# A change to a kernel

A Trainium2 kernel in raw Bass for eight cores. Each change is traced through the code before it is run; then its result is given, and at the end why.

## The inputs

From the reference program:

~~~python
kernel_name = 'mk_macaron_d1_jaxref_1024_b41fd2'
def setup_inputs(seed: int = 0):
    np.random.seed(seed)
    _w = jnp.asarray
    def _L0_attn_setup():
        import jax, jax.numpy as jnp
        import numpy as np
        D = 1024
        H = 16
        DH = D // H
        B, N = (4, 1024)
        key = jax.random.key(seed)
        k0, k1, k2 = jax.random.split(key, 3)
        x = jax.random.normal(k0, (B, N, D), jnp.float32)
        Wkqv = jax.random.normal(k1, (H, D, 2 * D + DH), jnp.float32) * 0.02
        bkqv = jnp.zeros((H, 2 * D + DH), jnp.float32)
        Wp = jax.random.normal(k2, (D, D), jnp.float32) * 0.02
        bp = jnp.zeros((D,), jnp.float32)
        return {'x': x, 'Wkqv': Wkqv, 'bkqv': bkqv, 'Wp': Wp, 'bp': bp}
    _L0_attn_in = _L0_attn_setup()
    def _L0_ffn_setup():
        import jax, jax.numpy as jnp
        import numpy as np
        DM = 1024
        NEXPERTS = 32
        EXPERTSETS = 4
        EXPERTSIZE = 32
        BATCH, SEQ = (4, 2048)
        key = jax.random.key(seed)
        k0, k1, k2, k3 = jax.random.split(key, 4)
        scale = 0.02
        x = jax.random.normal(k0, (BATCH, SEQ, DM), jnp.float32)
        controller = jax.random.normal(k1, (DM, NEXPERTS, EXPERTSETS), jnp.float32) * scale
        f1 = jax.random.normal(k2, (DM, NEXPERTS, EXPERTSETS, EXPERTSIZE), jnp.float32) * scale
        bias = jnp.zeros((NEXPERTS, EXPERTSETS, EXPERTSIZE), jnp.float32)
        f2 = jax.random.normal(k3, (NEXPERTS, EXPERTSETS, EXPERTSIZE, DM), jnp.float32) * scale
        return {'x': x, 'controller': controller, 'f1': f1, 'bias': bias, 'f2': f2}
    _L0_ffn_in = _L0_ffn_setup()
    _d = {
        "L0_attn_x": _L0_attn_in["x"],
        "L0_attn_Wkqv": _L0_attn_in["Wkqv"],
        "L0_attn_bkqv": _L0_attn_in["bkqv"],
        "L0_attn_Wp": _L0_attn_in["Wp"],
        "L0_attn_bp": _L0_attn_in["bp"],
        "L0_ffn_controller": _L0_ffn_in["controller"],
        "L0_ffn_f1": _L0_ffn_in["f1"],
        "L0_ffn_bias": _L0_ffn_in["bias"],
        "L0_ffn_f2": _L0_ffn_in["f2"],
    }
    _x0 = _d["L0_attn_x"]
    _d["L0_attn_x"] = jax.random.normal(jax.random.fold_in(jax.random.key(seed), 1), (8, 2048, 1024), dtype=_x0.dtype)
    del _x0
    return _d
~~~

## The kernel

This version passes the check below. Parts that the changes do not touch are left out, as marked.

~~~python
import contextlib
import numpy as np
import ml_dtypes
import concourse.bass as bass
import concourse.mybir as mybir
from concourse.bass_utils import run_bass_kernel_spmd
F32 = mybir.dt.float32
BF16 = mybir.dt.bfloat16
AF = mybir.ActivationFunctionType
ALU = mybir.AluOpType
AX = mybir.AxisListType.X
N_CORE = 8
T = 2048
D = 1024
H = 16
NESF = 4096
OF = 2112
NSTEP = 16 * H
ORDER = [3, 15, 0, 14, 1, 13, 2, 12, 4, 11, 5, 10, 6, 9, 7, 8]
def runs(first, n, longest):
    out = []
    for i in range(n):
        if out and (first + i) % 6 and out[-1][1] < longest:
            out[-1][1] += 1
        else:
            out.append([i, 1])
    return out
def banks_of(qb):
    return (qb + 4) // 4
def halves_of(k):
    return 1 if ORDER[k % 16] < 8 else 2
def ring_uses():
    uses, first = [], {}
    def add(kind, i, n):
        first[kind, i] = len(uses)
        uses.extend((kind, i, j) for j in range(n))
    for h in range(H):
        for ib in range(8):
            add("M", 8 * h + ib, 2)
            if h > 0 and ib < 2:
                add("T", 16 * h - 2 + ib, halves_of(16 * h - 2 + ib))
            if h > 0 and h % 2 == 0 and ib == 5:
                add("A", h // 2 - 1, 2)
        add("Q", h, 32)
        if h % 2 == 0:
            add("V", h // 2, 16)
        for p in range(16):
            k = 16 * h + p
            add("S", k, banks_of(ORDER[p]))
            if p >= 2:
                add("T", k - 2, halves_of(k - 2))
    add("T", NSTEP - 2, halves_of(NSTEP - 2))
    add("T", NSTEP - 1, halves_of(NSTEP - 1))
    add("A", H // 2 - 1, 2)
    return uses, first
USES, FIRST = ring_uses()
SCORES, PIECES, TURNED, TURNED_V = [0], [0], [0], [0]
for _k in range(NSTEP):
    _nb = banks_of(ORDER[_k % 16])
    SCORES.append(SCORES[-1] + _nb)
    PIECES.append(PIECES[-1] + len(runs(FIRST["S", _k], _nb, 2)))
    TURNED.append(TURNED[-1] + halves_of(_k))
    TURNED_V.append(TURNED_V[-1] + halves_of(_k) - 1)
def xa_use(f, late, n):
    return 32 * f + 16 * late + n
def landed(u):
    return 16 * (4 * (u // 32) + u % 16 // 4 + 1)
def stored(u):
    return 16 * (u // 4 - 3)
def _host_consts():
    bf = ml_dtypes.bfloat16
    p, t = np.arange(128)[:, None], np.arange(128)[None, :]
    ident = np.eye(128, dtype=bf)
    ident32 = np.eye(128, dtype=np.float32)
    mneg = np.where(t > p, np.float32(-1e30), np.float32(0.0)).astype(np.float32)
    tie = np.tile(np.linspace(0.0, 1e-6, 32, dtype=np.float32), (128, 1))
    gmask = (p // 32 == np.arange(4)[None, :]).astype(bf)
    pmask = (t // 32 == p % 4).astype(bf)
    spread = np.concatenate([(p == 32 * q + t // 4) for q in range(4)], axis=1).astype(bf)
    return ident, ident32, mneg, np.ascontiguousarray(tie), gmask, pmask, np.ascontiguousarray(spread)
def build_program():
    nc = bass.Bass("TRN2", target_bir_lowering=False,
                   detect_race_conditions=False)
    x_in = nc.dram_tensor("x", [T, D], F32, kind="ExternalInput").ap()
    wkqv = nc.dram_tensor("wkqv", [H, D, OF], F32, kind="ExternalInput").ap()
    wqT = nc.dram_tensor("wqT", [H, D, D], F32, kind="ExternalInput").ap()
    wkT = nc.dram_tensor("wkT", [H, D, D], F32, kind="ExternalInput").ap()
    wv = nc.dram_tensor("wv", [D, D], F32, kind="ExternalInput").ap()
    bkqv = nc.dram_tensor("bkqv", [H, OF], F32, kind="ExternalInput").ap()
    bv_r = nc.dram_tensor("bv_r", [1, D], F32, kind="ExternalInput").ap()
    bqT = nc.dram_tensor("bqT", [128, 8 * H], F32, kind="ExternalInput").ap()
    bkT = nc.dram_tensor("bkT", [128, 8 * H], F32, kind="ExternalInput").ap()
    wp = nc.dram_tensor("wp", [D, D], F32, kind="ExternalInput").ap()
    bp_r = nc.dram_tensor("bp_r", [1, D], F32, kind="ExternalInput").ap()
    ctrl = nc.dram_tensor("ctrl", [D, 128], F32, kind="ExternalInput").ap()
    f1 = nc.dram_tensor("f1", [16, 128, 2048], F32, kind="ExternalInput").ap()
    fbias_dc = nc.dram_tensor("fbias_c", [128, 32], F32, kind="ExternalInput").ap()
    f2 = nc.dram_tensor("f2", [NESF, D], F32, kind="ExternalInput").ap()
    c_ident = nc.dram_tensor("c_ident", [128, 128], BF16, kind="ExternalInput").ap()
    c_mneg = nc.dram_tensor("c_mneg", [128, 128], F32, kind="ExternalInput").ap()
    c_ident32 = nc.dram_tensor("c_ident32", [128, 128], F32, kind="ExternalInput").ap()
    c_tie = nc.dram_tensor("c_tie", [128, 32], F32, kind="ExternalInput").ap()
    c_gmask = nc.dram_tensor("c_gmask", [128, 4], BF16, kind="ExternalInput").ap()
    c_pmask = nc.dram_tensor("c_pmask", [128, 128], BF16, kind="ExternalInput").ap()
    c_spread = nc.dram_tensor("c_spread", [128, 512], BF16, kind="ExternalInput").ap()
    out = nc.dram_tensor("out", [T, D], F32, kind="ExternalOutput").ap()
    xs1 = nc.dram_tensor("xs1", [T, D], F32, kind="Internal").ap()
    xs2 = nc.dram_tensor("xs2", [T, D], F32, kind="Internal").ap()
    def block(t, n):
        return t[128 * n: 128 * (n + 1), :]
    stk = contextlib.ExitStack()
    with stk:
        def sem(name):
            return stk.enter_context(nc.semaphore(name))
# ... lines 115 to 142 left out
        p_tp = sem("p_tp")
        p_sa = sem("p_sa")
        p_lt = sem("p_lt")
        p_av = sem("p_av")
# ... lines 147 to 163 left out
        v_wc = sem("v_wc")
        v_v = sem("v_v")
        v_nm = sem("v_nm")
        v_o = sem("v_o")
        v_tp = sem("v_tp")
        a_own = sem("a_own")
        a_inv = sem("a_inv")
        a_e = sem("a_e")
# ... lines 172 to 177 left out
        a_ex = sem("a_ex")
        a_tp = sem("a_tp")
# ... lines 180 to 185 left out
        def sb(st, name, shape, dt, **k):
            return st.enter_context(nc.sbuf_tensor(name, shape, dt, **k))
        ident = sb(stk, "ident", [128, 128], BF16)
# ... lines 189 to 199 left out
        psB = pst.enter_context(nc.psum_tensor("psB", [128, 6144], BF16))
        pst.close()
        psF = stk.enter_context(nc.psum_tensor("psF", [128, 3072], F32))
        psT = pst.enter_context(nc.psum_tensor("psT", [128, 2048], BF16))
        pst.close()
        psO = stk.enter_context(nc.psum_tensor("psO", [128, 1024], F32))
        def bank(b, w=512, off=0):
            return psF[:, 512 * b + off: 512 * b + off + w]
        def pbank(b):
            return bank(b) if b < 6 else psO[:, 512 * (b - 6): 512 * (b - 5)]
        p1 = contextlib.ExitStack()
        X = sb(p1, "X", [128, 65536], BF16)
# ... lines 212 to 235 left out
        p2 = contextlib.ExitStack()
# ... lines 237 to 242 left out
        V_sb = sb(p2, "V_sb", [128, 2048], BF16)
        stg = sb(p2, "stg", [128, 2048], BF16)
        wv_sb = sb(p2, "wv_sb", [128, 8 * 130], BF16)
        c_sb = sb(p2, "c_sb", [128, H], F32)
        u_sb = sb(p2, "u_sb", [128, 16], F32)
        w_sb = sb(p2, "w_sb", [128, 16], F32)
        t_sb = sb(p2, "t_sb", [128, 32], F32)
        mxv = sb(p2, "mxv", [128, 16], F32)
        nmx = sb(p2, "nmx", [128, 8], F32)
        smx = sb(p2, "smx", [128, 16], F32)
        lsum = sb(p2, "lsum", [128, 8], F32)
        sb(p2, "fill1", [128, 376], F32)
        Q_sb = sb(p2, "Q_sb", [128, 16384], BF16)
        sa = sb(p2, "sa", [128, 16384], BF16)
        M_sb = sb(p2, "M_sb", [128, 8192], BF16)
        P_sb = [sb(p2, f"P_sb{i}", [128, 2048 if i % 2 else 1024], BF16) for i in range(4)]
        PT_sb = [sb(p2, f"PT_sb{i}", [128, 2048 if i % 2 else 1024], BF16) for i in range(4)]
        bqT_sb = sb(p2, "bqT_sb", [128, 8 * H], F32)
        bkT_sb = sb(p2, "bkT_sb", [128, 8 * H], F32)
        ones = sb(p2, "ones", [128, 128], F32)
        p2.close()
        rstk.close()
        def slot(u):
            return xa[:, 1024 * (u % 4): 1024 * (u % 4 + 1)]
        def f1_slot(k):
            t = f1s if k % 4 < 2 else xlb
            return t[:, 2048 * (k % 2): 2048 * (k % 2 + 1)]
        def f2_slot(i):
            return f2s[:, 4096 * (i % 2): 4096 * (i % 2 + 1)]
        X5 = X[:].rearrange("p (i c e g) -> p i c e g", i=4, c=8, e=128)
        def expert_out(s, n, dh):
            o = 16384 * (n // 4) + 2048 * (2 * (n % 4) + dh) + 512 * s
            return X[:, o: o + 512]
        def di_banks(f):
            return [0, 1, 2, 3] if f == 0 else [2, 3, 7]
        DI_V = [[1, 3, 5], [2, 5]]
        DI_A = [[c for c in range(8) if c not in v] for v in DI_V]
        def di_evacuated(f, r):
            n, c = r // 8, r % 8
            mine, sm = (DI_V, v_di) if c in DI_V[f] else (DI_A, a_di)
            before = 16 * len(mine[0]) if f == 1 else 0
            return sm, before + len(mine[f]) * n + mine[f].index(c) + 1
        def f2_evacuated(f, r):
            m = 64 * f + r // 2 + 1
            return (v_f2 if r % 2 else a_f2), m
        def ffn_sync(e, f, src, dst):
            def load(n):
                u = xa_use(f, 0, n)
                if n >= 4:
                    e.wait_ge(p_t, 2 * (16 * f + n - 3))
                    e.wait_ge(g_ca, 16 * f + n - 3)
                e.dma_start(slot(u), block(src, n)).then_inc(s_xa[u % 4], 16)
            for n in range(4):
                load(n)
            if f == 1:
                e.wait_ge(p_av, NSTEP)
            e.dma_start(ctrl_sb[:].rearrange("p (c n) -> p c n", c=8),
                        ctrl.rearrange("(c p) n -> p c n", p=128)).then_inc(s_ctl, 16)
# ... lines 301 to 320 left out
        def sync_program(e):
            e.dma_start(ident32[:], c_ident32).then_inc(s_const, 16)
            e.dma_start(ident[:], c_ident).then_inc(s_const, 16)
            e.dma_start(tie[:], c_tie).then_inc(s_const, 16)
            e.dma_start(gmask[:], c_gmask).then_inc(s_const, 16)
# ... lines 326 to 339 left out
        def ffn_pool(e, f):
            def load_f1(k):
                if k >= 4:
                    e.wait_ge(p_f1, 16 * f + k - 3)
                e.dma_start(f1_slot(k), f1[k]).then_inc(s_f1[k % 4], 16)
            def load_f2(i):
                s, dh = i // 2, i % 2
                if i >= 2:
                    e.wait_ge(p_f2, 128 * f + 16 * (i - 1))
                e.dma_start(f2_slot(i).rearrange("p (b d) -> p b d", b=8),
                            f2.rearrange("(s b p) d -> s p b d", s=4, b=8)[
                                s, :, :, 512 * dh: 512 * (dh + 1)]).then_inc(s_f2[i % 2], 16)
            if f == 0:
                e.memset(inner[:], 0.0).then_inc(g_z, 1)
            else:
                e.wait_ge(p_s, SCORES[NSTEP])
                e.dma_start(wp_sb[:].rearrange("p (c d) -> p c d", c=8),
                            wp.rearrange("(c p) d -> p c d", p=128)).then_inc(s_wp, 16)
            load_f1(0)
            load_f1(1)
            def norm(n):
                u = xa_use(f, 0, n)
                e.wait_ge(v_nmi, 16 * f + n + 1)
                if f == 1:
                    e.wait_ge(s_so[u % 4], stored(u))
                e.tensor_scalar(slot(u), slot(u), stat[:, 16 + n % 4: 17 + n % 4],
                                stat[:, 20 + n % 4: 21 + n % 4],
                                op0=ALU.mult, op1=ALU.add).then_inc(g_ap, 1)
            norm(0)
            for n in range(16):
# ... lines 370 to 394 left out
            def load(n):
                u = xa_use(f, 1, n)
                if n < 4:
                    e.wait_ge(p_f2, 128 * f + (112 if n < 2 else 128))
                else:
                    e.wait_ge(s_so[u % 4], stored(u - 4))
                e.dma_start(slot(u), block(src, n)).then_inc(s_xd[u % 4], 16)
            for n in range(4):
                load(n)
            for n in range(16):
                if f == 0:
# ... lines 406 to 408 left out
                    e.wait_ge(a_ap2, n + 1)
                    e.tensor_tensor(slot(u), slot(u), bp_row[:], ALU.add).then_inc(g_bp, 1)
                if 1 <= n and n + 3 < 16:
                    load(n + 3)
                if f == 0 and n == 7:
                    head_weights(e, 0)
        def head_weights(e, h):
            e.wait_ge(p_cb, 8)
            if h > 0:
                e.wait_ge(p_m, 16 * h)
            e.dma_start(wq_sb[:].rearrange("p (c i) -> p c i", c=8),
                        wqT[h].rearrange("(c p) i -> p c i", p=128)).then_inc(s_wqk, 16)
            e.dma_start(wk_sb[:].rearrange("p (c i) -> p c i", c=8),
                        wkT[h].rearrange("(c p) i -> p c i", p=128)).then_inc(s_wqk, 16)
# ... lines 423 to 426 left out
            def natural(col, h):
                nonlocal nn
                for c in range(8):
                    if nn >= 4:
                        e.wait_ge(v_nat, nn - 3)
                    e.dma_start(nat[nn % 4][:], wkqv[h, 128 * c: 128 * (c + 1),
                                                     col: col + 1024]).then_inc(s_nat[nn % 4], 16)
                    nn += 1
            def value_weights(g):
                if g > 0:
                    e.wait_ge(p_v, 16 * g)
                e.dma_start(wv_sb[:].rearrange("p (c n) -> p c n", c=8)[:, :, 0:128],
                            wv.rearrange("(c p) n -> p c n", p=128)[
                                :, :, 128 * g: 128 * (g + 1)]).then_inc(s_wv, 16)
            def key_row(h):
                if h > 0:
                    e.wait_ge(v_nat, nn)
                e.dma_start(bk_row[:], bkqv[h, 0:1024].partition_broadcast(128)
                            ).then_inc(s_bk, 16)
# ... lines 446 to 463 left out
        def ffn_pe(e, f):
            if f == 0:
                e.wait_ge(s_const, 128)
            else:
                e.wait_ge(a_ex, PIECES[NSTEP])
                e.wait_ge(v_o, NSTEP)
                e.wait_ge(a_sa, H)
                e.wait_ge(s_wp, 16)
            def project(n, cs=range(8)):
                if n > 0 and cs[0] == 0:
                    e.wait_ge(v_pa, n)
                for c in cs:
                    for dh in range(2):
                        i = e.matmul(bank(dh), sa[:, 1024 * n + 128 * c: 1024 * n + 128 * (c + 1)],
                                     wp_sb[:, 1024 * c + 512 * dh: 1024 * c + 512 * (dh + 1)],
                                     start=(c == 0), stop=(c == 7))
                if cs[-1] == 7:
                    i.then_inc(p_pj, 1)
            def tokens(n):
                m = 16 * f + n
                e.wait_ge(g_ap, m + 1)
                for hf in range(2):
                    if m > 0:
                        e.wait_ge(a_e, 2 * m - 1 + hf)
                    for q in range(4):
                        c = 4 * hf + q
                        i = e.transpose(bank(4 + hf, 128, 128 * q),
                                        slot(xa_use(f, 0, n))[:, 128 * c: 128 * (c + 1)],
                                        ident32[:])
                    i.then_inc(p_t, 1)
            def logits(t):
                m = 16 * f + 4 * t
                e.wait_ge(a_e, 2 * m + 8)
                if t == 0:
                    e.wait_ge(s_ctl, 16 * (f + 1))
                elif t > 0:
                    e.wait_ge(v_bd, m)
                for c in range(8):
                    i = e.matmul(pbank(6), ctrl_sb[:, 128 * c: 128 * (c + 1)],
                                 xlnT[:, 512 * c: 512 * (c + 1)],
                                 start=(c == 0), stop=(c == 7))
                i.then_inc(p_lg, 1)
            def choices(t):
                e.wait_ge(v_lg, 4 * f + t + 1)
                for q in range(4):
                    i = e.transpose(psT[:, 128 * q: 128 * (q + 1)],
                                    permT[:, 512 * t + 128 * q: 512 * t + 128 * (q + 1)], ident[:])
                i.then_inc(p_pt, 1)
            def dispatch(n):
# ... lines 513 to 516 left out
                for c in range(8):
# ... lines 518 to 520 left out
                    if r >= len(banks):
                        e.wait_ge(*di_evacuated(f, r - len(banks)))
                    e.matmul(pbank(banks[r % len(banks)]),
                             xlb[:, 1024 * (n % 4) + 128 * c: 1024 * (n % 4) + 128 * (c + 1)],
# ... lines 525 to 555 left out
            def select(s):
                for t in range(4):
                    m = 4 * s + t
                    if m >= 2:
                        e.wait_ge(v_sel, 16 * f + m - 1)
                    e.matmul(pbank(6 + m % 2), spread[:, 128 * s: 128 * (s + 1)],
                             permT[:, 512 * t: 512 * (t + 1)],
                             start=True, stop=True).then_inc(p_sel, 1)
            def second(s):
                e.wait_ge(a_in, 16 * f + 4 * s + 4)
                e.wait_ge(v_in, 16 * f + 4 * s + 4)
                for dh in range(2):
                    i2 = 2 * s + dh
                    e.wait_ge(s_f2[i2 % 2], 16 * (4 * f + i2 // 2 + 1))
                    for n in range(16):
                        r = 32 * s + 16 * dh + n
# ... lines 572 to 582 left out
                        i.then_inc(p_f2, 1)
            e.wait_ge(a_di, 16 * sum(len(a) for a in DI_A[:f + 1]))
            e.wait_ge(v_di, 16 * sum(len(v) for v in DI_V[:f + 1]))
            first(0)
            for s in range(4):
# ... lines 588 to 594 left out
            def turn_normed(n):
                e.wait_ge(a_ap2, n + 1)
                if n >= 2:
                    e.wait_ge(a_lt, n - 1)
                for c in range(8):
                    i = e.transpose(psT[:, 1024 * (n % 2) + 128 * c: 1024 * (n % 2) + 128 * (c + 1)],
                                    lnb[:, 1024 * (n % 2) + 128 * c: 1024 * (n % 2) + 128 * (c + 1)],
                                    ident[:])
                i.then_inc(p_lt, 1)
# ... lines 604 to 617 left out
        def ring_release(n):
            kind, i, j = USES[n]
            if kind == "M":
                return v_m, 2 * i + j + 1
            if kind == "Q":
                return a_q, 32 * i + j + 1
            if kind == "V":
                return v_v, 16 * i + j + 1
            if kind == "A":
                return a_sa, 2 * i + j + 1
            if kind == "T":
                return (a_tp, i + 1) if j == 0 else (v_tp, TURNED_V[i + 1])
            r = runs(FIRST["S", i], banks_of(ORDER[i % 16]), 2)
            piece = max(x for x in range(len(r)) if r[x][0] <= j)
            return a_ex, PIECES[i] + piece + 1
        def attn_pe(e):
            def take(n):
                if n >= 6:
                    e.wait_ge(*ring_release(n - 6))
                return n % 6
            def values(k):
                n = ORDER[k % 16] + 1
                c0 = 64 * ((k // 16) % 2)
                e.wait_ge(a_tp, k + 1)
                if TURNED_V[k + 1]:
                    e.wait_ge(v_tp, TURNED_V[k + 1])
                if k >= 2:
                    e.wait_ge(v_o, k - 1)
                for i2 in range(n):
                    i = e.matmul(psO[:, 512 * (k % 2): 512 * (k % 2) + 64],
                                 PT_sb[k % 4][:, 128 * i2: 128 * (i2 + 1)],
                                 V_sb[:, 128 * i2 + c0: 128 * i2 + c0 + 64],
                                 start=(i2 == 0), stop=(i2 == n - 1))
                i.then_inc(p_av, 1)
            def turn(k):
                n = ORDER[k % 16] + 1
                e.wait_ge(a_ex, PIECES[k + 1])
                for j in range(halves_of(k)):
                    b = take(FIRST["T", k] + j)
                    for i2 in range(8 * j, min(n, 8 * j + 8)):
                        o = 1024 * b + 128 * (i2 - 8 * j)
                        i = e.transpose(psB[:, o: o + 128],
                                        P_sb[k % 4][:, 128 * i2: 128 * (i2 + 1)], ident[:])
                    i.then_inc(p_tp, 1)
            def turn_outputs(g):
                e.wait_ge(v_o, 32 * (g + 1))
                for j in range(2):
                    b = take(FIRST["A", g] + j)
                    for q in range(8):
                        i = e.transpose(psB[:, 1024 * b + 128 * q: 1024 * b + 128 * (q + 1)],
                                        stg[:, 128 * (8 * j + q): 128 * (8 * j + q + 1)], ident[:])
                    i.then_inc(p_sa, 1)
            e.wait_ge(v_cb, 32)
# ... lines 671 to 677 left out
            for h in range(H):
                e.wait_ge(s_wqk, 32 * (h + 1))
                for ib in range(8):
                    for jh in range(2):
                        b = take(FIRST["M", 8 * h + ib] + jh)
                        for c in range(8):
                            i = e.matmul(bank(b),
                                         wq_sb[:, 1024 * c + 128 * ib: 1024 * c + 128 * (ib + 1)],
                                         wk_sb[:, 1024 * c + 512 * jh: 1024 * c + 512 * (jh + 1)],
                                         start=(c == 0), stop=(c == 7))
                        i.then_inc(p_m, 1)
                    if h > 0 and ib < 2:
                        turn(16 * h - 2 + ib)
                    if h > 0 and 1 <= ib <= 3:
                        values(16 * h - 4 + ib)
                    if h > 0 and h % 2 == 0 and ib == 5:
                        turn_outputs(h // 2 - 1)
                for ts in range(4):
                    for jb in range(8):
                        if ts == 0:
                            e.wait_ge(v_m, 16 * h + (15 if jb < 4 else 16))
                        b = take(FIRST["Q", h] + 8 * ts + jb)
                        for c in range(8):
                            i = e.matmul(bank(b),
# ... lines 702 to 716 left out
                for p in range(16):
# ... lines 718 to 723 left out
                    for i2 in range(banks_of(qb)):
                        kw = min(512, 128 * (qb + 1) - 512 * i2)
                        b = take(FIRST["S", k] + i2)
                        for c in range(8):
                            i = e.matmul(bank(b, kw),
                                         Q_sb[:, 2048 * c + 128 * qb: 2048 * c + 128 * (qb + 1)],
                                         ln2_fm[:, 2048 * c + 512 * i2: 2048 * c + 512 * i2 + kw],
                                         start=(c == 0), stop=(c == 7))
                        i.then_inc(p_s, 1)
                    if p >= 2:
                        turn(k - 2)
                    if p >= 3:
                        if p == 3 and h % 2 == 0:
                            e.wait_ge(v_v, 16 * (h // 2 + 1))
                        values(k - 3)
            turn(NSTEP - 2)
            values(NSTEP - 3)
            turn(NSTEP - 1)
            values(NSTEP - 2)
            values(NSTEP - 1)
            turn_outputs(H // 2 - 1)
        def pe_program(e):
            ffn_pe(e, 0)
            attn_pe(e)
            ffn_pe(e, 1)
        own = {"v": 0, "a": 0}
        def vstep(i):
            i.then_inc(v_own, 1)
            own["v"] += 1
            return own["v"]
        def moments(e, x, n, done):
            o, q = 12 * (n % 4), n % 4
            e.bn_stats(bnst[:, o: o + 6], x[:, 0:512])
            w = vstep(e.bn_stats(bnst[:, o + 6: o + 12], x[:, 512:1024]))
            e.wait_ge(v_own, w)
            w = vstep(e.bn_aggr(stat[:, 2 * q: 2 * q + 2], bnst[:, o: o + 12]))
            e.wait_ge(v_own, w)
            e.tensor_scalar_add(stat[:, 8 + q: 9 + q], stat[:, 2 * q + 1: 2 * q + 2],
                                1e-5).then_inc(done, 1)
        def shift(e, n, done):
            q = n % 4
            e.scalar_tensor_tensor(stat[:, 20 + q: 21 + q], stat[:, 2 * q: 2 * q + 1], -1.0,
                                   stat[:, 16 + q: 17 + q], ALU.mult, ALU.mult).then_inc(done, 1)
        def ffn_dve(e, f):
# ... lines 768 to 819 left out
            def inner_dve(s):
                if s >= 2:
                    e.wait_ge(p_f2, 128 * f + 32 * (s - 1))
                for k in range(4 * s, 4 * s + 4):
                    e.wait_ge(p_f1, 16 * f + k + 1)
                    for h in range(2):
                        for q in range(2, 4):
                            dst, src = inner_of(k, h, q)
                            i = e.tensor_scalar(dst, src, fb[32 * q: 32 * (q + 1),
                                                             2 * k + h: 2 * k + h + 1], 0.0,
                                                op0=ALU.add, op1=ALU.max)
                    i.then_inc(v_in, 1)
# ... lines 832 to 847 left out
            for n in range(16):
                u = xa_use(f, 1, n)
                e.wait_ge(s_xd[u % 4], landed(u))
                for dh in range(2):
                    xh = slot(u)[:, 512 * dh: 512 * (dh + 1)]
                    e.wait_ge(p_cb, 32 * f + 2 * n + dh + 1)
                    e.scalar_tensor_tensor(xh, bank(2 * (n % 3) + dh), 0.5, xh,
                                           ALU.mult, ALU.add).then_inc(v_cb, 1)
                if f == 0:
                    e.wait_ge(v_cb, 2 * n + 2)
# ... lines 858 to 864 left out
        def dispatched(e, f, n, c, copy):
            banks = di_banks(f)
            e.wait_ge(p_di, 128 * f + 8 * n + c + 1)
            return copy(X5[:, n // 4, c, :, 4 * (n % 4): 4 * (n % 4) + 4],
                        pbank(banks[(8 * n + c) % len(banks)]).rearrange("p (s g) -> p s g", g=4))
        def inner_of(k, h, q):
            ps = slice(32 * q, 32 * (q + 1))
            o = 4096 * ((k // 4) % 2) + 512 * (2 * (k % 4) + h)
            dst = inner[ps, o: o + 512].rearrange("p (i b e g) -> p i b e g", i=4, b=4, e=8)
            b = 512 * (4 + k % 2) + 256 * h
            src = psF[ps, b: b + 256].rearrange("p (i e b g) -> p i e b g", i=4, e=4, b=4)
            return dst[:, :, :, 4 * h + q, :], src[:, :, q, :, :]
        def attn_dve(e):
# ... lines 878 to 887 left out
            def natural(row, to, blocks=range(8)):
                nonlocal nn
                for c in blocks:
                    e.wait_ge(s_nat[nn % 4], 16 * (nn // 4 + 1))
                    e.scalar_tensor_tensor(nat[nn % 4][:], nat[nn % 4][:], 1.0 / 32.0, row[:],
                                           ALU.mult, ALU.mult,
                                           accum_out=to[:, c: c + 1]).then_inc(v_nat, 1)
                    nn += 1
            def query_bias(h, blocks=range(8)):
                e.wait_ge(s_bq, 16 * (h + 1))
                natural(bq_row, u_sb[:, 8 * (h % 2): 8 * (h % 2) + 8], blocks)
            def key_bias(h):
                e.wait_ge(s_bk, 16 * (h + 1))
                natural(bk_row, w_sb[:, 8 * (h % 2): 8 * (h % 2) + 8])
            def output(k):
                qb, h = ORDER[k % 16], k // 16
                np_ = PIECES[k + 1] - PIECES[k]
                if k % 32 == 0 and k > 0:
                    e.wait_ge(p_sa, 2 * (k // 32))
                e.wait_ge(a_ex, PIECES[k + 1])
                w = vstep(e.reduce_sum(lsum[:, k % 4: k % 4 + 1],
                                       smx[:, 4 * (k % 4): 4 * (k % 4) + np_], AX))
                e.wait_ge(v_own, w)
                w = vstep(e.reciprocal(lsum[:, 4 + k % 4: 5 + k % 4], lsum[:, k % 4: k % 4 + 1]))
                e.wait_ge(p_av, k + 1)
                e.wait_ge(v_own, w)
                e.tensor_scalar_mul(stg[:, 128 * qb + 64 * (h % 2): 128 * qb + 64 * (h % 2) + 64],
                                    psO[:, 512 * (k % 2): 512 * (k % 2) + 64],
                                    lsum[:, 4 + k % 4: 5 + k % 4]).then_inc(v_o, 1)
            def turned(k):
                n = ORDER[k % 16] + 1
                if n > 8:
                    e.wait_ge(p_tp, TURNED[k + 1])
                    if k >= 4:
                        e.wait_ge(p_av, k - 3)
                    b = (FIRST["T", k] + 1) % 6
                    e.tensor_copy(PT_sb[k % 4][:, 1024: 128 * n],
                                  psB[:, 1024 * b: 1024 * b + 128 * (n - 8)]).then_inc(v_tp, 1)
            e.wait_ge(p_c, 1)
            e.tensor_copy(c_sb[:], psO[:, 0:H]).then_inc(v_c, 1)
            for h in range(H):
                for ib in range(8):
                    for jh in range(2):
                        n = 2 * ib + jh
                        e.wait_ge(p_m, 16 * h + n + 1)
                        e.tensor_copy(M_sb[:, 1024 * ib + 512 * jh: 1024 * ib + 512 * (jh + 1)],
                                      bank((FIRST["M", 8 * h + ib] + jh) % 6)).then_inc(v_m, 1)
                    if h > 0 and ib < 2:
                        turned(16 * h - 2 + ib)
                    if h > 0 and 1 <= ib <= 3:
                        output(16 * h - 4 + ib)
                    query_bias(h, [ib])
                if h == 0:
                    key_bias(0)
                if h % 2 == 1 and h + 1 < H:
                    e.wait_ge(v_wc, h // 2 + 1)
                if h + 1 < H:
# ... lines 945 to 949 left out
                if h % 2 == 0:
                    for tb in range(16):
# ... lines 952 to 955 left out
                        e.tensor_tensor(V_sb[:, 128 * tb: 128 * (tb + 1)], bank(b, 128),
                                        bv_row[:, 64 * h: 64 * h + 128], ALU.add).then_inc(v_v, 1)
                    e.wait_ge(v_v, 16 * (h // 2 + 1))
                for p in range(16):
                    k = 16 * h + p
# ... lines 961 to 965 left out
                    if nb > 1:
                        e.wait_ge(p_s, SCORES[k] + nb - 1)
                    for i0, n in runs(FIRST["S", k], nb - 1, 8):
                        b = (FIRST["S", k] + i0) % 6
                        vstep(e.reduce_max(mxv[:, m0 + nv: m0 + nv + 1], bank(b, 512 * n), AX))
                        nv += 1
                    b = (FIRST["S", k] + nb - 1) % 6
                    e.wait_ge(p_s, SCORES[k] + nb)
                    w = vstep(e.tensor_tensor(bank(b, 128, kw - 128), bank(b, 128, kw - 128),
                                              mneg[:], ALU.add))
# ... lines 976 to 978 left out
                    e.wait_ge(v_own, w)
                    w = vstep(e.reduce_max(nmx[:, k % 4: k % 4 + 1], mxv[:, m0: m0 + nv], AX,
                                           negate=True))
                    t = t_sb[:, 2 * qb + h % 2: 2 * qb + h % 2 + 1]
                    e.wait_ge(v_own, w)
                    e.scalar_tensor_tensor(nmx[:, 4 + k % 4: 5 + k % 4], nmx[:, k % 4: k % 4 + 1],
                                           t, t, ALU.subtract, ALU.add).then_inc(v_nm, 1)
                    if p >= 2:
                        turned(k - 2)
                    if p >= 3:
                        output(k - 3)
            turned(NSTEP - 2)
            output(NSTEP - 3)
            turned(NSTEP - 1)
            output(NSTEP - 2)
            output(NSTEP - 1)
        def dve_program(e):
            e.wait_ge(s_const, 128)
            ffn_dve(e, 0)
            attn_dve(e)
            ffn_dve(e, 1)
        def astep(i):
            i.then_inc(a_own, 1)
            own["a"] += 1
            return own["a"]
        def deviation(e, n, done):
            q = n % 4
            w = astep(e.activation(stat[:, 12 + q: 13 + q], stat[:, 8 + q: 9 + q], AF.Ln))
            e.wait_ge(a_own, w)
            e.activation(stat[:, 16 + q: 17 + q], stat[:, 12 + q: 13 + q], AF.Exp,
                         scale=-0.5).then_inc(done, 1)
        def normed(e, dst, src, n):
            q = n % 4
            return e.activation(dst, src, AF.Identity, bias=stat[:, 20 + q: 21 + q],
                                scale=stat[:, 16 + q: 17 + q])
        def ffn_act(e, f):
            def copy(dst, src):
                return e.activation(dst, src, AF.Copy)
# ... lines 1017 to 1031 left out
            def inner_act(s):
                if s >= 2:
                    e.wait_ge(p_f2, 128 * f + 32 * (s - 1))
                for k in range(4 * s, 4 * s + 4):
                    e.wait_ge(p_f1, 16 * f + k + 1)
                    for h in range(2):
                        for q in range(2):
                            dst, src = inner_of(k, h, q)
                            i = e.activation(dst, src, AF.Relu,
                                             bias=fb[32 * q: 32 * (q + 1),
                                                     2 * k + h: 2 * k + h + 1])
                    i.then_inc(a_in, 1)
# ... lines 1044 to 1050 left out
            def turned_normed(n):
                e.wait_ge(p_lt, n + 1)
                copy(ln2_fm[:].rearrange("p (c t) -> p c t", c=8)[:, :, 128 * n: 128 * (n + 1)],
                     psT[:, 1024 * (n % 2): 1024 * (n % 2 + 1)].rearrange(
                         "p (c t) -> p c t", c=8)).then_inc(a_lt, 1)
# ... lines 1056 to 1068 left out
                turned_normed(15)
        def attn_act(e):
            def turned(k):
                n = min(8, ORDER[k % 16] + 1)
                e.wait_ge(p_tp, TURNED[k] + 1)
                if k >= 4:
                    e.wait_ge(p_av, k - 3)
                b = FIRST["T", k] % 6
                e.activation(PT_sb[k % 4][:, 0: 128 * n], psB[:, 1024 * b: 1024 * b + 128 * n],
                             AF.Copy).then_inc(a_tp, 1)
            def turned_outputs(g):
                for j in range(2):
                    b = (FIRST["A", g] + j) % 6
                    e.wait_ge(p_sa, 2 * g + j + 1)
                    e.activation(
                        sa[:].rearrange("p (i c q) -> p i c q", i=16, c=8)[:, 8 * j: 8 * j + 8, g, :],
                        psB[:, 1024 * b: 1024 * (b + 1)].rearrange("p (i q) -> p i q", i=8),
                        AF.Copy).then_inc(a_sa, 1)
            for h in range(H):
                if h > 0:
                    turned(16 * h - 2)
                    turned(16 * h - 1)
                    if h % 2 == 0:
                        turned_outputs(h // 2 - 1)
                e.wait_ge(v_nat, 8 if h == 0 else 16 * h + 16)
                for n in range(32):
                    ts, jb = n // 8, n % 8
                    e.wait_ge(p_q, 32 * h + n + 1)
                    e.activation(
                        Q_sb[:, 2048 * jb + 512 * ts: 2048 * jb + 512 * (ts + 1)],
                        bank((FIRST["Q", h] + n) % 6), AF.Identity,
                        bias=u_sb[:, 8 * (h % 2) + jb: 8 * (h % 2) + jb + 1],
                        scale=1.0 / 32.0).then_inc(a_q, 1)
                for p in range(16):
                    k = 16 * h + p
                    qb = ORDER[p]
                    W = 128 * (qb + 1)
                    nb = banks_of(qb)
                    if p >= 2:
                        turned(k - 2)
                    e.wait_ge(v_nm, k + 1)
                    if k >= 4:
                        e.wait_ge(p_tp, TURNED[k - 3])
                    for x, (i0, n) in enumerate(runs(FIRST["S", k], nb, 2)):
                        c0 = 512 * i0
                        c1 = min(W, 512 * (i0 + n))
                        e.activation(P_sb[k % 4][:, c0: c1],
                                     bank((FIRST["S", k] + i0) % 6, c1 - c0), AF.Exp,
                                     bias=nmx[:, 4 + k % 4: 5 + k % 4],
                                     accum_out=smx[:, 4 * (k % 4) + x: 4 * (k % 4) + x + 1]
                                     ).then_inc(a_ex, 1)
            turned(NSTEP - 2)
            turned(NSTEP - 1)
            turned_outputs(H // 2 - 1)
        def act_program(e):
            e.wait_ge(s_const, 128)
            ffn_act(e, 0)
            attn_act(e)
            ffn_act(e, 1)
        blk = stk.enter_context(nc.Block())
# ... lines 1129 to 1160 left out
    ident, ident32, mneg, tie, gmask, pmask, spread = _host_consts()
# ... lines 1162 to 1173 left out
~~~

## The check

Each version is built for the chip and then run in the instruction-level simulator with its race detector on. The run must end, and the outputs must be finite and agree with the reference within bounds. A version can fail by a data race, a semaphore race, a deadlock, NaN or inf, wrong values, a read of memory that it has not written, or a refusal by the build. The simulator fills memory that was never written with NaN and refuses most reads of bytes that still belong to an earlier tile.

## Change 1, to the kernel above

~~~diff
--- before.py
+++ after.py
@@ -27,8 +27,9 @@
     return out
 def banks_of(qb):
     return (qb + 4) // 4
-def halves_of(k):
-    return 1 if ORDER[k % 16] < 8 else 2
+def chunks_of(k):
+    n = ORDER[k % 16] + 1
+    return [(0, n)] if n <= 8 else [(0, 8), (8, n - 8)]
 def ring_uses():
     uses, first = [], {}
     def add(kind, i, n):
@@ -37,9 +38,7 @@
     for h in range(H):
         for ib in range(8):
             add("M", 8 * h + ib, 2)
-            if h > 0 and ib < 2:
-                add("T", 16 * h - 2 + ib, halves_of(16 * h - 2 + ib))
-            if h > 0 and h % 2 == 0 and ib == 5:
+            if h > 0 and h % 2 == 0 and ib == 7:
                 add("A", h // 2 - 1, 2)
         add("Q", h, 32)
         if h % 2 == 0:
@@ -47,20 +46,15 @@
         for p in range(16):
             k = 16 * h + p
             add("S", k, banks_of(ORDER[p]))
-            if p >= 2:
-                add("T", k - 2, halves_of(k - 2))
-    add("T", NSTEP - 2, halves_of(NSTEP - 2))
-    add("T", NSTEP - 1, halves_of(NSTEP - 1))
     add("A", H // 2 - 1, 2)
     return uses, first
 USES, FIRST = ring_uses()
-SCORES, PIECES, TURNED, TURNED_V = [0], [0], [0], [0]
+SCORES, PIECES, TURNED = [0], [0], [0]
 for _k in range(NSTEP):
     _nb = banks_of(ORDER[_k % 16])
     SCORES.append(SCORES[-1] + _nb)
     PIECES.append(PIECES[-1] + len(runs(FIRST["S", _k], _nb, 2)))
-    TURNED.append(TURNED[-1] + halves_of(_k))
-    TURNED_V.append(TURNED_V[-1] + halves_of(_k) - 1)
+    TURNED.append(TURNED[-1] + len(chunks_of(_k)))
 def xa_use(f, late, n):
     return 32 * f + 16 * late + n
 def landed(u):
@@ -165,7 +159,6 @@
         v_v = sem("v_v")
         v_nm = sem("v_nm")
         v_o = sem("v_o")
-        v_tp = sem("v_tp")
         a_own = sem("a_own")
         a_inv = sem("a_inv")
         a_e = sem("a_e")
@@ -249,9 +242,9 @@
         t_sb = sb(p2, "t_sb", [128, 32], F32)
         mxv = sb(p2, "mxv", [128, 16], F32)
         nmx = sb(p2, "nmx", [128, 8], F32)
-        smx = sb(p2, "smx", [128, 16], F32)
-        lsum = sb(p2, "lsum", [128, 8], F32)
-        sb(p2, "fill1", [128, 376], F32)
+        smx = sb(p2, "smx", [128, 32], F32)
+        lsum = sb(p2, "lsum", [128, 16], F32)
+        sb(p2, "fill1", [128, 352], F32)
         Q_sb = sb(p2, "Q_sb", [128, 16384], BF16)
         sa = sb(p2, "sa", [128, 16384], BF16)
         M_sb = sb(p2, "M_sb", [128, 8192], BF16)
@@ -625,40 +618,46 @@
                 return v_v, 16 * i + j + 1
             if kind == "A":
                 return a_sa, 2 * i + j + 1
-            if kind == "T":
-                return (a_tp, i + 1) if j == 0 else (v_tp, TURNED_V[i + 1])
             r = runs(FIRST["S", i], banks_of(ORDER[i % 16]), 2)
             piece = max(x for x in range(len(r)) if r[x][0] <= j)
             return a_ex, PIECES[i] + piece + 1
+        def piece_of(k, blk):
+            r = runs(FIRST["S", k], banks_of(ORDER[k % 16]), 2)
+            return PIECES[k] + 1 + max(x for x in range(len(r)) if r[x][0] <= blk // 4)
+        def turned_behind(k, i2):
+            n = len(chunks_of(k - 2))
+            if k % 2 == 0:
+                return range(n) if i2 == 0 else range(0)
+            return range(i2 - 1, min(i2, n)) if i2 else range(0)
         def attn_pe(e):
             def take(n):
                 if n >= 6:
                     e.wait_ge(*ring_release(n - 6))
                 return n % 6
             def values(k):
-                n = ORDER[k % 16] + 1
                 c0 = 64 * ((k // 16) % 2)
-                e.wait_ge(a_tp, k + 1)
-                if TURNED_V[k + 1]:
-                    e.wait_ge(v_tp, TURNED_V[k + 1])
-                if k >= 2:
-                    e.wait_ge(v_o, k - 1)
+                e.wait_ge(a_tp, TURNED[k + 2])
+                if k > 0:
+                    e.wait_ge(v_o, k)
+                for j in range(2):
+                    n = ORDER[(k + j) % 16] + 1
+                    for i2 in range(n):
+                        i = e.matmul(psO[:, 64 * j: 64 * (j + 1)],
+                                     PT_sb[(k + j) % 4][:, 128 * i2: 128 * (i2 + 1)],
+                                     V_sb[:, 128 * i2 + c0: 128 * i2 + c0 + 64],
+                                     start=(i2 == 0), stop=(i2 == n - 1))
+                i.then_inc(p_av, 2)
+            def turn(k, x):
+                first_, n = chunks_of(k)[x]
+                e.wait_ge(a_ex, piece_of(k, first_ + n - 1))
+                if k + x > 0:
+                    e.wait_ge(a_tp, TURNED[k] + x)
+                o = 1024
                 for i2 in range(n):
-                    i = e.matmul(psO[:, 512 * (k % 2): 512 * (k % 2) + 64],
-                                 PT_sb[k % 4][:, 128 * i2: 128 * (i2 + 1)],
-                                 V_sb[:, 128 * i2 + c0: 128 * i2 + c0 + 64],
-                                 start=(i2 == 0), stop=(i2 == n - 1))
-                i.then_inc(p_av, 1)
-            def turn(k):
-                n = ORDER[k % 16] + 1
-                e.wait_ge(a_ex, PIECES[k + 1])
-                for j in range(halves_of(k)):
-                    b = take(FIRST["T", k] + j)
-                    for i2 in range(8 * j, min(n, 8 * j + 8)):
-                        o = 1024 * b + 128 * (i2 - 8 * j)
-                        i = e.transpose(psB[:, o: o + 128],
-                                        P_sb[k % 4][:, 128 * i2: 128 * (i2 + 1)], ident[:])
-                    i.then_inc(p_tp, 1)
+                    i = e.transpose(psT[:, o + 128 * i2: o + 128 * (i2 + 1)],
+                                    P_sb[k % 4][:, 128 * (first_ + i2): 128 * (first_ + i2 + 1)],
+                                    ident[:])
+                i.then_inc(p_tp, 1)
             def turn_outputs(g):
                 e.wait_ge(v_o, 32 * (g + 1))
                 for j in range(2):
@@ -687,10 +686,13 @@
                                          start=(c == 0), stop=(c == 7))
                         i.then_inc(p_m, 1)
                     if h > 0 and ib < 2:
-                        turn(16 * h - 2 + ib)
-                    if h > 0 and 1 <= ib <= 3:
-                        values(16 * h - 4 + ib)
-                    if h > 0 and h % 2 == 0 and ib == 5:
+                        for x in range(len(chunks_of(16 * h - 2 + ib))):
+                            turn(16 * h - 2 + ib, x)
+                    if h > 0 and ib == 1:
+                        values(16 * h - 4)
+                    if h > 0 and ib == 4:
+                        values(16 * h - 2)
+                    if h > 0 and h % 2 == 0 and ib == 7:
                         turn_outputs(h // 2 - 1)
                 for ts in range(4):
                     for jb in range(8):
@@ -730,17 +732,18 @@
                                          ln2_fm[:, 2048 * c + 512 * i2: 2048 * c + 512 * i2 + kw],
                                          start=(c == 0), stop=(c == 7))
                         i.then_inc(p_s, 1)
-                    if p >= 2:
-                        turn(k - 2)
-                    if p >= 3:
-                        if p == 3 and h % 2 == 0:
-                            e.wait_ge(v_v, 16 * (h // 2 + 1))
-                        values(k - 3)
-            turn(NSTEP - 2)
-            values(NSTEP - 3)
-            turn(NSTEP - 1)
+                        if p >= 5 and p % 2 == 1 and i2 == 1:
+                            if p == 5 and h % 2 == 0:
+                                e.wait_ge(v_v, 16 * (h // 2 + 1))
+                            values(k - 5)
+                        if p >= 2:
+                            for x in turned_behind(k, i2):
+                                turn(k - 2, x)
+            for k in range(NSTEP - 2, NSTEP):
+                for x in range(len(chunks_of(k))):
+                    turn(k, x)
+            values(NSTEP - 4)
             values(NSTEP - 2)
-            values(NSTEP - 1)
             turn_outputs(H // 2 - 1)
         def pe_program(e):
             ffn_pe(e, 0)
@@ -899,30 +902,24 @@
             def key_bias(h):
                 e.wait_ge(s_bk, 16 * (h + 1))
                 natural(bk_row, w_sb[:, 8 * (h % 2): 8 * (h % 2) + 8])
-            def output(k):
-                qb, h = ORDER[k % 16], k // 16
-                np_ = PIECES[k + 1] - PIECES[k]
+            def outputs(k):
+                h = k // 16
                 if k % 32 == 0 and k > 0:
                     e.wait_ge(p_sa, 2 * (k // 32))
-                e.wait_ge(a_ex, PIECES[k + 1])
-                w = vstep(e.reduce_sum(lsum[:, k % 4: k % 4 + 1],
-                                       smx[:, 4 * (k % 4): 4 * (k % 4) + np_], AX))
+                e.wait_ge(a_ex, PIECES[k + 2])
+                for j in range(2):
+                    m = (k + j) % 8
+                    np_ = PIECES[k + j + 1] - PIECES[k + j]
+                    w = vstep(e.reduce_sum(lsum[:, m: m + 1], smx[:, 4 * m: 4 * m + np_], AX))
                 e.wait_ge(v_own, w)
-                w = vstep(e.reciprocal(lsum[:, 4 + k % 4: 5 + k % 4], lsum[:, k % 4: k % 4 + 1]))
-                e.wait_ge(p_av, k + 1)
+                m = k % 8
+                w = vstep(e.reciprocal(lsum[:, 8 + m: 10 + m], lsum[:, m: m + 2]))
+                e.wait_ge(p_av, k + 2)
                 e.wait_ge(v_own, w)
-                e.tensor_scalar_mul(stg[:, 128 * qb + 64 * (h % 2): 128 * qb + 64 * (h % 2) + 64],
-                                    psO[:, 512 * (k % 2): 512 * (k % 2) + 64],
-                                    lsum[:, 4 + k % 4: 5 + k % 4]).then_inc(v_o, 1)
-            def turned(k):
-                n = ORDER[k % 16] + 1
-                if n > 8:
-                    e.wait_ge(p_tp, TURNED[k + 1])
-                    if k >= 4:
-                        e.wait_ge(p_av, k - 3)
-                    b = (FIRST["T", k] + 1) % 6
-                    e.tensor_copy(PT_sb[k % 4][:, 1024: 128 * n],
-                                  psB[:, 1024 * b: 1024 * b + 128 * (n - 8)]).then_inc(v_tp, 1)
+                for j in range(2):
+                    c0 = 128 * ORDER[(k + j) % 16] + 64 * (h % 2)
+                    e.tensor_scalar_mul(stg[:, c0: c0 + 64], psO[:, 64 * j: 64 * (j + 1)],
+                                        lsum[:, 8 + m + j: 9 + m + j]).then_inc(v_o, 1)
             e.wait_ge(p_c, 1)
             e.tensor_copy(c_sb[:], psO[:, 0:H]).then_inc(v_c, 1)
             for h in range(H):
@@ -932,10 +929,10 @@
                         e.wait_ge(p_m, 16 * h + n + 1)
                         e.tensor_copy(M_sb[:, 1024 * ib + 512 * jh: 1024 * ib + 512 * (jh + 1)],
                                       bank((FIRST["M", 8 * h + ib] + jh) % 6)).then_inc(v_m, 1)
-                    if h > 0 and ib < 2:
-                        turned(16 * h - 2 + ib)
-                    if h > 0 and 1 <= ib <= 3:
-                        output(16 * h - 4 + ib)
+                    if h > 0 and ib == 2:
+                        outputs(16 * h - 4)
+                    if h > 0 and ib == 5:
+                        outputs(16 * h - 2)
                     query_bias(h, [ib])
                 if h == 0:
                     key_bias(0)
@@ -983,15 +980,10 @@
                     e.wait_ge(v_own, w)
                     e.scalar_tensor_tensor(nmx[:, 4 + k % 4: 5 + k % 4], nmx[:, k % 4: k % 4 + 1],
                                            t, t, ALU.subtract, ALU.add).then_inc(v_nm, 1)
-                    if p >= 2:
-                        turned(k - 2)
-                    if p >= 3:
-                        output(k - 3)
-            turned(NSTEP - 2)
-            output(NSTEP - 3)
-            turned(NSTEP - 1)
-            output(NSTEP - 2)
-            output(NSTEP - 1)
+                    if p >= 5 and p % 2 == 1:
+                        outputs(k - 5)
+            outputs(NSTEP - 4)
+            outputs(NSTEP - 2)
         def dve_program(e):
             e.wait_ge(s_const, 128)
             ffn_dve(e, 0)
@@ -1069,13 +1061,13 @@
                 turned_normed(15)
         def attn_act(e):
             def turned(k):
-                n = min(8, ORDER[k % 16] + 1)
-                e.wait_ge(p_tp, TURNED[k] + 1)
                 if k >= 4:
                     e.wait_ge(p_av, k - 3)
-                b = FIRST["T", k] % 6
-                e.activation(PT_sb[k % 4][:, 0: 128 * n], psB[:, 1024 * b: 1024 * b + 128 * n],
-                             AF.Copy).then_inc(a_tp, 1)
+                for x, (first_, n) in enumerate(chunks_of(k)):
+                    e.wait_ge(p_tp, TURNED[k] + x + 1)
+                    o = 1024
+                    e.activation(PT_sb[k % 4][:, 128 * first_: 128 * (first_ + n)],
+                                 psT[:, o: o + 128 * n], AF.Copy).then_inc(a_tp, 1)
             def turned_outputs(g):
                 for j in range(2):
                     b = (FIRST["A", g] + j) % 6
@@ -1115,7 +1107,7 @@
                         e.activation(P_sb[k % 4][:, c0: c1],
                                      bank((FIRST["S", k] + i0) % 6, c1 - c0), AF.Exp,
                                      bias=nmx[:, 4 + k % 4: 5 + k % 4],
-                                     accum_out=smx[:, 4 * (k % 4) + x: 4 * (k % 4) + x + 1]
+                                     accum_out=smx[:, 4 * (k % 8) + x: 4 * (k % 8) + x + 1]
                                      ).then_inc(a_ex, 1)
             turned(NSTEP - 2)
             turned(NSTEP - 1)
~~~

### Trace

1. Diff, hunk by hunk.
- `chunks_of` replaces `halves_of`: (first block, count) pairs.
- `ring_uses`: the "T" uses leave the six-bank ring; "A" moves from `ib == 5` to `ib == 7`.
- `TURNED` counts chunks; `TURNED_V` and `v_tp` go.
- `smx` 16→32, `lsum` 8→16, `fill1` 376→352.
- `ring_release` loses T; `piece_of` and `turned_behind` are new.
- `values(k)` does a pair into `psO[:, 0:128]`, `p_av` += 2; `turn(k, x)` writes `psT` from 1024, guarded by `a_tp`.
- PE schedule: turns between score banks, pairs at odd p ≥ 5, at ib 1 and 4, and at the tail.
- DVE: `outputs` does pairs, `turned` goes; ACT `turned` copies every chunk.
- Exp writes `smx` at `4 * (k % 8) + x`.

2. PSUM geometry. `psF`/`psB` take 12288 bytes, banks 0–5; `psO`/`psT` take 4096 bytes, banks 6–7. `psT[:, 1024:2048]` is bank 7 and `psO[:, 0:128]` is bank 6. Eight blocks of 128 BF16 end at column 2048, so a chunk fits. Turns and values are in different banks.

3. Does PE overwrite bank 7 while ACT copies it? `e.wait_ge(a_tp, TURNED[k] + x)` requires every earlier chunk copied, one increment per chunk. ACT waits `p_tp >= TURNED[k] + x + 1`. For k=1: TURNED[1]=1; chunk 0 needs a_tp 1, chunk 1 needs a_tp 2. Turn (0,0) skips it, but waits on `a_ex` of step 0, which ACT issues after `turned_normed(15)`, the previous printed ACT use of bank 7; ScalarE is strict FIFO. Closed by those waits.

4. Two groups share bank 6. Group j=1 starts with `start=(i2 == 0)`, clearing bits over the bank. Group j=0 has already issued its last matmul and needs no further accumulation. The Trainium skill's PSUM page says only bits are cleared, not data, and that matmuls complete in program order. The data of columns 0–63 stays. DVE reads only after `p_av >= k + 2`, raised on the last matmul, and the next pair waits `v_o >= k`, which the previous `outputs(k-2)` brings to exactly k. For k=0 the old `psO[:, 0:H]` read precedes the `v_m` increments that PE awaits for its Q matmuls. No collision.

5. Is `then_inc(p_av, 2)` accepted? The Trainium skill's overview lists increments of 1 for compute semaphores, without stating that the builder or simulator refuses another. This remains a small risk. Values themselves work: `turned(k)` waits k-3; for k=6 that is 3, met by the jump to 4; for k=7 it is 4, pair (2,3) done. Slot k%4 was last read by step k-4, which lies in that pair in both parities. The final value is 256 = NSTEP, as `ffn_sync` requires.

6. Are all chunks turned exactly once? Even p have qb 3,0,1,2,4,5,6,7: one chunk each, emitted at i2=0 two steps later. Odd p have qb 15,14,13,12,11,10,9,8: two chunks, emitted at i2=1 and 2 of the step p+2; those steps have 4 or 3 banks, so i2=2 exists. At i2=3, `range(2, 2)` is empty. Steps 14 and 15 are turned at ib 0 and 1 of the next head, or at the tail. `piece_of` takes the last block's bank, e.g. k=1 chunk 0: block 7, bank 1; the piece with that start covers it. Complete.

7. Deadlock in the steady state. Odd k, PE i2=1: `values(k-5)` needs a_tp TURNED[k-3] (ACT step k-2) and v_o k-5 (DVE step k-2, `outputs(k-7)`). Both depend only on earlier PE work. `turn(k-2, 1)` needs chunk 0 copied by ACT at step k, whose `p_av >= k-5` comes from `values(k-7)`. Even k: `turned(k-2)` needs the pair issued at step k-1. Ring with T gone: k=15 bank 2 looks back six uses to step 13, whose exp needs only older turns. The loop closes forward.

8. Head boundary, h=1. PE ib 1: turn 15, then `values(12)` with a_tp TURNED[14] and v_o 12, given by `outputs(10)` at p=15. DVE ib 2 `outputs(12)` waits p_av 14. PE ib 4 `values(14)` needs v_o 14 from that call; DVE ib 5 waits p_av 16. M uses at ib 0–2 look back to steps 13–15, whose exps need no later turn than step 13's. For h=2, ib 7: `turn_outputs(0)` needs v_o 32, given at ib 5; ring order is M then A in both `ring_uses` and PE. No cycle.

9. Tail: turned(255) needs p_av 252, from `values(250)` at p=15. Then values 252, 254, with `outputs` in the same order. `ffn_pe(1)` no longer obtains bank 7 from `v_o` (di_banks(1) includes 7), but `values(254)` already waited a_tp TURNED[256] on PE. Closed.

10. `smx`/`lsum` reuse. The exp of step k waits v_nm k+1. For k=8, DVE has by then run `outputs(0)` and `outputs(2)`; slot 0 was read, with its `v_own` wait. For k=13, `outputs(6)` was called at step 11, beyond step 5. Pieces: at most 4 banks with runs ≤2 and one wrap give ≤3, within 4 columns. `m` is even, so `m: m + 2` stays inside 8 and `8 + m: 10 + m` inside 16. The second reduce's `w` covers both. Size changes are +16+8−24 floats: zero.

11. Does `nmx[4 + k % 4]` lose its protection? Previously `output(k-4)` waited a_ex before step k wrote. Now at k=9 the last `outputs(2)` covers only step 3, while the slot's reader is step 5. But DVE first waits all scores of step 9, and PE issued `turn(7-1=6...)` at step 8 earlier, which waits a_ex of step 6, beyond 5. In general step k-1's turn covers step k-3. For p=0 and 1, turns in the prior head cover steps 12 and 13; for p=2 and 3, ib 0 and 1 cover 14 and 15. Closed by `e.wait_ge(a_ex, piece_of(...))` plus `p_s`.

12. `P_sb` reuse: exp waits `p_tp >= TURNED[k-3]`, so step k-4 is fully transposed. `V_sb`: the even-head rewrite follows `outputs(16h-2)` with p_av 16h, and the first new read at p=5 waits `v_v`. `stg`: `outputs(32)` waits p_sa 2, issued at ib 7 before. All ordered.

13. Left-out parts of `attn_pe`, `attn_dve` and `ffn_act` are not judged. Operands are legal: DVE reads one PSUM input, and ACT copies BF16 from PSUM to SBUF.

14. Weighing: no fault follows from the printed lines. The riskiest access is PE's write to single-buffered bank 7, closed by `e.wait_ge(a_tp, TURNED[k] + x)`; the residual doubt is the increment of 2 and unseen lines. The forecast is a pass.

Verdict before the run: it passes the check (chance of passing: 84 in 100).

### Result

The version passed the check. It also gave the right result on a Trainium2 chip.

## Why change 1 passed

A near version failed with a data race:

~~~text
PsumBankConflict: PSUM bank conflict (core 0): Activation READ(psT) and the earlier PE WRITE(psO) both use PSUM bank 6, partitions 0-31, and nothing orders them: the earlier instruction is PE instruction #2480 and engine Activation is only synchronized with PE instructions through #2466.
Prior Instruction I-4291 :  PE Matmult out=[dt.float32@psO_set:[[1024, 128], [1, 64]]] in=[dt.bfloat16@V_sb_set+384:[[2048, 128], [1, 64]], dt.bfloat16@PT_sb0_set+384:[[1024, 128], [1, 128]]] start_tensor_calc=False stop_tensor_calc=True tile_size=(128, 128) tile_position=(0, 0)  update:S[p_av]++1
[cut]
~~~

From that version to this one (the hunks that bear on the fault; 9 others are left out):

~~~diff
--- before.py
+++ after.py
@@ -30,12 +30,5 @@
 def chunks_of(k):
     n = ORDER[k % 16] + 1
-    if n <= 6:
-        return [(0, 0, n)]
-    out = [(1, 0, min(n, 8))]
-    if n > 8:
-        out.append((0, 8, min(n - 8, 6)))
-    if n > 14:
-        out.append((1, 14, n - 14))
-    return out
+    return [(0, n)] if n <= 8 else [(0, 8), (8, n - 8)]
 def ring_uses():
     uses, first = [], {}
@@ -63,9 +56,4 @@
     PIECES.append(PIECES[-1] + len(runs(FIRST["S", _k], _nb, 2)))
     TURNED.append(TURNED[-1] + len(chunks_of(_k)))
-_last = [0, 0]
-for _k in range(NSTEP):
-    for _s, _, _ in chunks_of(_k):
-        SLOT_FREE.append(_last[_s])
-        _last[_s] = len(SLOT_FREE)
 def xa_use(f, late, n):
     return 32 * f + 16 * late + n
@@ -637,10 +625,8 @@
             r = runs(FIRST["S", k], banks_of(ORDER[k % 16]), 2)
             return PIECES[k] + 1 + max(x for x in range(len(r)) if r[x][0] <= blk // 4)
-        def chunk_at(slot_):
-            return 1024 if slot_ else 256
         def turned_behind(k, i2):
-            n, nb = len(chunks_of(k - 2)), banks_of(ORDER[k % 16])
-            if i2 == nb - 1:
-                return range(max(0, i2 - 1), n) if nb > 1 else range(n)
+            n = len(chunks_of(k - 2))
+            if k % 2 == 0:
+                return range(n) if i2 == 0 else range(0)
             return range(i2 - 1, min(i2, n)) if i2 else range(0)
         def attn_pe(e):
@@ -650,22 +636,22 @@
                 return n % 6
             def values(k):
-                n = ORDER[k % 16] + 1
                 c0 = 64 * ((k // 16) % 2)
-                e.wait_ge(a_tp, TURNED[k + 1])
-                if k >= 2:
-                    e.wait_ge(v_o, k - 1)
-                for i2 in range(n):
-                    i = e.matmul(psO[:, 64 * (k % 2): 64 * (k % 2) + 64],
-                                 PT_sb[k % 4][:, 128 * i2: 128 * (i2 + 1)],
-                                 V_sb[:, 128 * i2 + c0: 128 * i2 + c0 + 64],
-                                 start=(i2 == 0), stop=(i2 == n - 1))
-                i.then_inc(p_av, 1)
+                e.wait_ge(a_tp, TURNED[k + 2])
+                if k > 0:
+                    e.wait_ge(v_o, k)
+                for j in range(2):
+                    n = ORDER[(k + j) % 16] + 1
+                    for i2 in range(n):
+                        i = e.matmul(psO[:, 64 * j: 64 * (j + 1)],
+                                     PT_sb[(k + j) % 4][:, 128 * i2: 128 * (i2 + 1)],
+                                     V_sb[:, 128 * i2 + c0: 128 * i2 + c0 + 64],
+                                     start=(i2 == 0), stop=(i2 == n - 1))
+                i.then_inc(p_av, 2)
             def turn(k, x):
-                slot_, first_, n = chunks_of(k)[x]
-                m = TURNED[k] + x
+                first_, n = chunks_of(k)[x]
                 e.wait_ge(a_ex, piece_of(k, first_ + n - 1))
-                if SLOT_FREE[m]:
-                    e.wait_ge(a_tp, SLOT_FREE[m])
-                o = chunk_at(slot_)
+                if k + x > 0:
+                    e.wait_ge(a_tp, TURNED[k] + x)
+                o = 1024
                 for i2 in range(n):
                     i = e.transpose(psT[:, o + 128 * i2: o + 128 * (i2 + 1)],
@@ -1072,7 +1064,7 @@
                 if k >= 4:
                     e.wait_ge(p_av, k - 3)
-                for x, (slot_, first_, n) in enumerate(chunks_of(k)):
+                for x, (first_, n) in enumerate(chunks_of(k)):
                     e.wait_ge(p_tp, TURNED[k] + x + 1)
-                    o = chunk_at(slot_)
+                    o = 1024
                     e.activation(PT_sb[k % 4][:, 128 * first_: 128 * (first_ + n)],
                                  psT[:, o: o + 128 * n], AF.Copy).then_inc(a_tp, 1)
~~~

The place most easily broken is ScalarE's copy of a turned chunk running beside PE's `values` writes. In this version the pair writes `psO[:, 64 * j: 64 * (j + 1)]` in bank 6, while `o = 1024` puts every chunk of `psT` in bank 7. The two never share a bank. Reuse of bank 7 is held by `e.wait_ge(a_tp, TURNED[k] + x)`.

The near version's `chunk_at` returned 256 for slot 0. Its columns were clear of the `values` output, which fills BF16 columns 0–255, but lay in the same 2 KiB bank. `SLOT_FREE` ordered chunk against chunk only, and `values(k)` waited `TURNED[k + 1]`, so a later step's slot-0 chunk could still be being copied.

The message's matmul has four blocks and reads `PT_sb0`: likely `values(0)`. The gap from 2466 to 2480 is 14, which fits eight score matmuls, two transposes of chunk (1,2) and four value matmuls. The reader is therefore likely the copy of chunk (1,1).

The rule is the message's and the Trainium skill's PSUM page's: two engines must be ordered by bank and quadrant, whatever the columns. In the earlier kernel turns used ring banks 0–5.

The trace in hindsight. The forecast was right. Step 2 decided it: bank 7 for turns, bank 6 for values, with step 3 closing reuse of bank 7 through `a_tp` and step 4 the sharing of bank 6 by two groups. Recounted: 256 as the final `p_av`, two chunks at every odd p, and a net size change of 16 + 8 − 24 = 0. The pass settles step 5's doubt about `then_inc(p_av, 2)` in the build and simulator, and the reported chip run gave the right result. Step 13 set the left-out parts of `attn_pe`, `attn_dve` and `ffn_act` aside rather than guessing. Step 3 names only the previous printed use of bank 7.

To carry over. When PSUM scratch for transposes is moved next to a matmul output, compare 2 KiB banks and not columns. If ScalarE or VectorE reads one while PE writes the other in the same bank and quadrant, a semaphore must order that pair.
